# A change to a kernel

A Trainium2 kernel in raw Bass. Each change is traced through the code before it is run; then its result is given, and at the end why.

## The inputs

From the reference program:

~~~python
kernel_name = 'mk_seq_preln_d1_jaxref_r4_7b0c52'
~~~

The reference program's inputs, by name, type and shape:

~~~text
L0_attn_x: float32 [2, 2048, 256]
L0_attn_Wq: float32 [256, 256]
L0_attn_Wk: float32 [256, 256]
L0_attn_Wv: float32 [256, 256]
L0_attn_Wb: float32 [256, 4]
L0_attn_conv_q: float32 [256, 1, 4]
L0_attn_conv_k: float32 [256, 1, 4]
L0_attn_conv_v: float32 [256, 1, 4]
L0_attn_g: float32 [64]
L0_attn_Wo: float32 [256, 256]
L0_ffn_centroids: float32 [8, 256]
L0_ffn_routing_bias: float32 [8]
L0_ffn_Wfc_r: float32 [8, 1024, 256]
L0_ffn_Wproj_r: float32 [8, 256, 1024]
L0_ffn_Wfc_sh: float32 [2, 1024, 256]
L0_ffn_Wproj_sh: float32 [2, 256, 1024]
~~~

## The kernel

This version passes the check below. Parts that the changes do not touch are left out, as marked.

~~~python
from contextlib import ExitStack
import numpy as np
import concourse.bass as bass
from concourse import mybir
ALU = mybir.AluOpType
ACT = mybir.ActivationFunctionType
F32 = mybir.dt.float32
F16 = mybir.dt.float16
I32 = mybir.dt.int32
AX_X = mybir.AxisListType.X
P = 128
BATCH, SEQ, D = 2, 2048, 256
TOK = BATCH * SEQ
NH, HD = 4, 64
# ... lines 15 to 17 left out
DB = D // P
GRP = 512
GT = GRP // P
GROUPS = TOK // GRP
ROUNDS = GROUPS // BATCH
GCH = GRP // CH
LEVELS = 6
FF = 1024
FB = FF // P
N_SH, N_RT, TOPK = 2, 8, 2
# ... lines 28 to 32 left out
CONSTS_MADE = 2 + 2 * BATCH
CONSTS_IN = 16 * 8
ROUTE_IN = 9
PROJ = 4 * DB
PROJ_ORDER = (2, 3, 6, 7, 4, 5, 0, 1)
CONV_ORDER = (2, 3, 4, 5, 0, 1)
XT = 256
SLOTS_A = 16
XB = XT // P
X_TILES = TOK // XT
TTOK = TOK // P
# ... lines 44 to 46 left out
IDX_COLS = R_TILES * XB
# ... lines 48 to 52 left out
FED = 7
FED_ROWS = [row_tile(n, 0) for n in range(FED)]
REST_ROWS = [row_tile(n, 1) for n in range(FED)] + [row_tile(n, h) for n in range(FED, GROUPS) for h in range(GRP // XT)]
EARLY = 5
FINAL = len(REST_ROWS) - EARLY
G_EARLY, G_ROUTED = FED, FED + EARLY
G_FINAL = G_ROUTED + R_TILES
U_EARLY, U_ROUTED = N_SH * FED, N_SH * (FED + EARLY)
U_FINAL = U_ROUTED + R_TILES
PEELED = 8
L_TILES = R_TILES + N_SH * FINAL
# ... lines 64 to 78 left out
class Ring:
    def __init__(self, banks, fills, sem_full, sem_empty):
        self.banks, self.fills = banks, fills
        self.at = {name: i for i, (name, _) in enumerate(fills)}
        self.sem_full, self.sem_empty = sem_full, sem_empty
        self.count = {e: sum(o == e for _, o in fills) for e in sem_empty}
        self.rank = [sum(o == e for _, o in fills[:i]) for i, (_, e) in enumerate(fills)]
    def bank(self, name):
        return self.banks[self.at[name] % len(self.banks)]
    def full(self, n, name):
        return self.sem_full, n * len(self.fills) + self.at[name] + 1
    def empty(self, n, name):
        i = self.at[name]
        e = self.fills[i][1]
        return self.sem_empty[e], n * self.count[e] + self.rank[i] + 1
    def free(self, n, name):
        i = self.at[name]
        if i >= len(self.banks):
            return self.empty(n, self.fills[i - len(self.banks)][0])
        last = [k for k in range(len(self.fills)) if k % len(self.banks) == i % len(self.banks)][-1]
# ... lines 99 to 108 stand in the diff
BACK_FILLS = (
    [("Y1", "act"), ("Z1", "dve")]
    + [(f"{w}{s - (w == 'XT')}", "dve" if w == "Z" else "act") for s in range(2, LEVELS) for w in ("Y", "XT", "Z")]
)
TAIL_FILLS = (
# ... lines 114 to 116 left out
    + [(f"attn{h}", "dve") for h in range(2)]
    + [(f"x2nT{d}", "act") for d in range(DB)]
# ... lines 119 to 126 stand in the diff
    @property
    def routed(self):
        return self.rows is None
    @property
    def i(self):
        return self.g - G_ROUTED
    @property
    def par(self):
        return self.k if self.half is not None else self.g % 2
    @property
    def turn(self):
# ... lines 138 to 144 left out
    def unit(self, e=0):
        if self.routed:
            return self.g + (U_ROUTED - G_ROUTED)
        if self.g < G_ROUTED:
            return N_SH * self.g + e
        return N_SH * (self.g - G_FINAL) + U_FINAL + e
    def unit_par(self, e=0):
        return (self.par + U_ROUTED - G_ROUTED) % 2 if self.routed else self.unit(e) % 2
    def shared(self):
        return self.g // 2 + 1 if self.g < G_ROUTED else (self.g - G_FINAL) // 2 + 1 + (
            sum(g % 2 == self.par for g in range(G_ROUTED)))
    def loaded(self):
        return self.shared() - sum(g % 2 == self.par for g in range(FED))
def fed_tile(n):
    return Tile(n, FED_ROWS[n])
# ... lines 160 to 166 left out
def final_tile(v):
    return Tile(G_FINAL + v, REST_ROWS[EARLY + v])
def late_units(eng, turn, up, down, between=None, spare=None, looped=L_TILES):
# ... lines 170 to 189 left out
    with eng.Fori(PEELED // 2, PEELED // 2 + pairs) as k:
        for j in range(2):
            up(looped_tile(k, j + 1), 0)
            turn(looped_tile(k, j + 2))
            down(looped_tile(k, j), 0)
    for k in range(base + PEELED + 2 * pairs, len(units)):
# ... lines 196 to 209 stand in the diff
SCATTER_LAG = 4
def run_attention(front, back, tail, ahead, down=None, up=None, behind=None, extra=None, lead=False):
    for t in range(GROUPS + 4):
        for slot in range(SLOTS_A):
            own = ((back, t - 2, GROUPS), (tail, t - 3, GROUPS), (front, t - 1, GROUPS), (ahead, t, GROUPS))
            fed = ((down, t - 5, FED), (up, t - 4, FED))
            for stage, n, last in (fed + own if lead else own):
# ... lines 217 to 220 left out
            for stage, n, last in (() if lead else fed):
                if stage and 0 <= n < last:
# ... lines 223 to 229 stand in the diff
    with ctx:
        def sb(name, shape, dt=F32):
            return ctx.enter_context(nc.sbuf_tensor(name, shape, dt))
        def sem(name):
            return ctx.enter_context(nc.semaphore(name))
# ... lines 235 to 238 left out
        W = sb("W", [P, SLOTS * PIECES, 2, PIECE], F16)
# ... lines 240 to 254 left out
        logits = sb("logits", [P, TTOK, N_RT])
# ... lines 256 to 265 left out
        xg, bt, yo, xs, hs = [], [], [], [], []
# ... lines 267 to 272 left out
        at = TABLE_ROOM
# ... lines 274 to 293 left out
        at = CONST_ROOM
# ... lines 295 to 306 left out
        at = 0
        acc, yt = [], []
# ... lines 309 to 319 left out
        Kr = kr_room.rearrange("p (d t) -> p d t", d=DB)
        xn = kr_room.rearrange("p (k d) -> p k d", k=GT)
        KbT = early(DB, GRP)
        sqK = KbT
        hist = [early(3 * DB, TAPS - 1) for _ in range(BATCH)]
        masks = early(LEVELS, P)
        CT = early(LEVELS - 1, GT, P)
        Y, room = carve(arena, CONST_ROOM, (GT, P))
        AT = Y
        XTr, room = carve(arena, room, (GT, P))
        X, QT, VT, KT, Kt, th = ([early(*shape)] for shape in ((GT, P), (DB, GRP), (DB, GRP), (DB, GRP), (GT, D), (DB, GRP)))
        assert arena_used[0] > EP * PIECE
        for rooms, shape in ((X, (GT, P)), (QT, (DB, GRP)), (VT, (DB, GRP)), (KT, (DB, GRP)), (Kt, (GT, D)), (th, (DB, GRP))):
            rooms.append(early(*shape))
# ... lines 334 to 342 left out
        minus_half = early(DB * GCH * BATCH)
# ... lines 344 to 371 left out
        ssq = early(GT * NH)
# ... lines 373 to 375 left out
        ps = ctx.enter_context(nc.psum_tensor("ps", [P, 8, 512], F32))
        const_in = sem("const_in")
        ident_in = sem("ident_in")
        proj_in = sem("proj_in")
        consts_made = sem("consts_made")
# ... lines 381 to 394 left out
        q_edges = sem("q_edges")
        edges_kept = sem("edges_kept")
# ... lines 397 to 402 left out
        silu_done = sem("silu_done")
        squares = sem("squares")
        rnorm = sem("rnorm")
        enorm = sem("enorm")
        kb_ready = sem("kb_ready")
        masked = sem("masked")
# ... lines 409 to 433 left out
        base_in = [sem(f"base_in{b}") for b in range(2)]
# ... lines 435 to 440 left out
        h_low = sem("h_low")
        down_done = sem("down_done")
        y_out = sem("y_out")
        y_stored = [sem(f"y_stored{b}") for b in range(2)]
# ... lines 445 to 464 left out
        y_in = [sem(f"y_in{b}") for b in range(len(SUMS))]
        combined = sem("combined")
        acc_out = sem("acc_out")
        kept = sem("kept")
        passed = sem("passed")
        fr = Ring([ps[:, b, :] for b in (0, 1)], FRONT_FILLS, sem("front_full"),
                  {"act": sem("front_act"), "dve": sem("front_dve")})
        bk = Ring([ps[:, b, :] for b in (2, 3)], BACK_FILLS, sem("back_full"),
                  {"act": sem("back_act"), "dve": sem("back_dve")})
        tl = Ring([ps[:, b, :] for b in (4, 7)], TAIL_FILLS, sem("tail_full"),
                  {"act": sem("tail_act"), "dve": sem("tail_dve")})
# ... lines 476 to 484 stand in the diff
            return ap[(n % BATCH) * SEQ + (n // BATCH) * GRP:(n % BATCH) * SEQ + (n // BATCH + 1) * GRP, :].rearrange(
                "(k p) d -> p k d", p=P)
        def rows_of(ap, t):
            return ap[bass.ds(t * XT, XT), :].rearrange("(k p) d -> p k d", p=P)
        def piece(n, half):
            return W[:, n:n + 1, half, :]
        def weight(slot, k, half, cols):
            if isinstance(slot, int):
# ... lines 493 to 508 left out
        def _(sp):
# ... lines 510 to 556 left out
            for n in range(GROUPS):
# ... lines 558 to 584 left out
                sp.wait_ge(base_ready, n + 1)
                sp.dma_start(tokens(base_d, n), xr).then_inc(tokens_out[b], 16)
                for p in PIECES_AT.get((n, 3), ()):
                    load_piece(p)
            for b in range(BATCH):
                sp.wait_ge(tokens_out[b], 32 * ROUNDS)
# ... lines 591 to 600 left out
            for v in range(EARLY):
                if v + 2 < EARLY:
                    load_tile(early_tile(v + 2))
                for e in range(N_SH):
                    load_before(N_SH * v + e)
                if v + 2 < EARLY:
                    load_base(early_tile(v + 2))
                store_acc(early_tile(v))
# ... lines 609 to 615 stand in the diff
                        sp.dma_start(acc[v], rows_of(acc_d, rows)).then_inc(acc_in[v], 16)
                    src = yt_d[TOPK * XT * rows:TOPK * XT * (rows + 1), :].rearrange("(k p c) d -> p k c d", p=P, c=TOPK)
# ... lines 618 to 623 stand in the diff
            for b in range(2):
                sp.wait_ge(y_stored[b], 16 * (G_ROUTED // 2))
                sp.wait_ge(y_scattered[b], 16 * XB * (R_TILES // 2))
# ... lines 627 to 638 stand in the diff
        @block.gpsimd
        def _(pool):
            pool.memset(ones, 1.0).then_inc(consts_made, 1)
            pool.memset(minus_half, -0.5).then_inc(consts_made, 1)
            for b in range(BATCH):
                pool.memset(hist[b], 0.0).then_inc(consts_made, 1)
                pool.memset(Sd[b], 0.0).then_inc(consts_made, 1)
# ... lines 646 to 653 stand in the diff
                        pool.wait_ge(const_in, CONSTS_IN)
                    if n:
                        pool.wait_ge(*bk.full(n - 1, f"Y{LEVELS - 1}"))
                    for s in range(1, LEVELS):
                        pool.tensor_tensor(CT[:, s - 1], AT, masks[:, s].unsqueeze(1).to_broadcast([P, GT, P]),
                                           ALU.mult).then_inc(masked, 1)
                if slot == 13:
                    pool.wait_ge(*fr.empty(n, "edges"))
                    kept_edges = esq[:, 0:DB * GCH * (b + 1)]
                    pool.tensor_tensor(kept_edges, kept_edges, minus_half[:, 0:DB * GCH * (b + 1)], ALU.pow).then_inc(enorm, 1)
            def back(slot, n, b):
                pass
            def tail(slot, n, b):
# ... lines 667 to 673 stand in the diff
                    pool.wait_ge(stats2, 4 * n + 4)
                    pool.tensor_tensor(rstd2, rstd2, minus_half[:, 0:GT], ALU.pow).then_inc(rstd2_ready, 1)
# ... lines 676 to 678 left out
            def ahead(slot, n, b):
                if slot == 4:
                    pool.wait_ge(stats, 4 * n + 4)
                    pool.tensor_tensor(rstd, rstd, minus_half[:, 0:GT], ALU.pow).then_inc(rstd_ready, 1)
            run_attention(front, back, tail, ahead)
            def gather(t, c, rows):
                pool.indirect_dma_start(
                    out=xg[t.par][:, c], out_offset=None, in_=x2n_d,
                    in_offset=bass.IndirectOffsetOnAxis(ap=rows, axis=0)).then_inc(x_gathered[t.par], 16)
            def gather_static(i):
                t = routed_tile(i)
                pool.wait_ge(x_turned, t.turn - 1)
                for c in range(XB):
                    gather(t, c, idx[:, XB * i + c:XB * i + c + 1])
            def scatter(t, c, rows):
                pool.indirect_dma_start(
                    out=yt_d, out_offset=bass.IndirectOffsetOnAxis(ap=rows, axis=0), in_=yo[t.par][:, c],
                    in_offset=None).then_inc(y_scattered[t.par], 16)
# ... lines 697 to 732 left out
            def load_final(q):
                t = routed_tile(R_TILES + q)
                pool.wait_ge(x_turned, t.turn - 1)
                for c in range(XB):
                    rows = REST_ROWS[EARLY + q // N_SH] * XT + c * P
                    pool.dma_start(xg[t.par][:, c], x2n_d[rows:rows + P, :]).then_inc(x_gathered[t.par], 16)
# ... lines 739 to 743 left out
        def _(act):
            act.wait_ge(consts_made, CONSTS_MADE)
# ... lines 746 to 748 left out
            def put(ring, n, name, dst):
                act.wait_ge(*ring.full(n, name))
                act.copy(dst, ring.bank(name)).then_inc(ring.empty(n, name)[0], 1)
            def front(slot, n, b):
                def silu(m):
                    i = CONV_ORDER.index(m)
# ... lines 755 to 769 stand in the diff
                                   scale=0.5 / (X_SCALE * W_SCALE)).then_inc(fr.empty(n, f"proj{3 * DB + d}")[0], 1)
                if slot == 0:
# ... lines 772 to 775 left out
                    act.copy(pre[:, :, 0:TAPS - 1], hist[b]).then_inc(hist_saved, 1)
                    project(2)
                    project(3)
                if slot == 1:
                    if n >= 2:
                        act.wait_ge(*tl.empty(n - 2, f"ZK{DB - 1}"))
# ... lines 782 to 785 left out
                if slot == 3:
                    if n >= 2:
                        act.wait_ge(v_products, n - 1)
                    project(4)
                if slot == 4:
                    silu(3)
                    project(5)
                    if n >= 2:
# ... lines 794 to 804 stand in the diff
                        put(fr, n, f"KT{d}", KT[b][:, d])
                    silu(0)
                if slot == 8:
                    silu(1)
                    act.wait_ge(silu_done, 3 * DB * (n + 1))
                    act.activation(sqE[:, 0:DB * GCH * (b + 1)].rearrange("p (c t) -> p c t", t=b + 1),
                                   edge(QT[b], b), ACT.Square).then_inc(edge_sq, 1)
                    act.wait_ge(pre_ready, 3 * DB * (n + 1))
                    act.copy(hist[b], pre[:, :, GRP:GRP + TAPS - 1]).then_inc(hist_set, 1)
                if slot == 9:
                    act.wait_ge(*fr.full(n, "AT"))
                    if n:
                        act.wait_ge(*bk.full(n - 1, f"Z{LEVELS - 1}"))
# ... lines 818 to 823 stand in the diff
                    put(fr, n, "X", X[b].rearrange("p k t -> p (k t)"))
            def back(slot, n, b):
                if slot < 10 and slot % 2 == 0:
                    s = slot // 2 + 1
                    put(bk, n, f"Y{s}", Y.rearrange("p k t -> p (k t)"))
                    if s > 1:
                        put(bk, n, f"XT{s - 1}", XTr.rearrange("p k t -> p (k t)"))
            def tail(slot, n, b):
                if slot == 1:
                    act.wait_ge(q_edges, n + 1)
                    for d in range(DB):
                        act.activation(qsqT[:, d], QT[b][:, d], ACT.Square, scale=EPS ** 0.5).then_inc(q_sq, 1)
                if slot == 3:
                    act.wait_ge(o_ready, n + 1)
                    for d in range(DB):
                        act.activation(osqT[:, d], oT[:, d], ACT.Square, scale=HD ** -0.5).then_inc(o_own_sq, 1)
                if slot == 6:
                    act.wait_ge(o_rms, n + 1)
                    act.copy(rms.rearrange("p k (h e) -> p (k h) e", h=NH),
                             oss.unsqueeze(2).to_broadcast([P, GT * NH, HD])).then_inc(rms_spread, 1)
# ... lines 844 to 846 left out
                if slot == 14 and n < FED:
                    act.wait_ge(*tl.empty(n, f"x2nT{DB - 1}"))
# ... lines 849 to 859 left out
            def normalise(n):
                act.wait_ge(nmr_ready, n + 1)
                if n:
                    act.wait_ge(*fr.full(n - 1, "tokK1"))
                    act.wait_ge(*ah.full(n - 1, "xnT1"))
# ... lines 865 to 867 left out
            def ahead(slot, n, b):
                if slot in (10, 11):
                    d = slot - 10
                    act.wait_ge(*ah.full(n, f"xnT{d}"))
                    act.activation(xnT[:, 0, d], ah.bank(f"xnT{d}"), ACT.Copy, scale=X_SCALE).then_inc(xnT_high, 1)
            def behind(slot, t):
                if slot == 11 and 0 <= t - 3 < GROUPS:
# ... lines 875 to 879 left out
            def high(n, b, c):
                act.wait_ge(gelu_done, 4 * n + c + 1)
# ... lines 882 to 889 stand in the diff
                        act.wait_ge(down_done, u - 1)
                    high(u, e, c)
            def split_piece(slot, t):
                for p in range(SH_PIECES):
                    if (slot, t) == SPLIT_AT[p]:
                        act.wait_ge(w_in[p % 2], 16 * (p // 2 + 1))
                        act.activation(piece(p, 0), wstage[:, p % 2:p % 2 + 1, :], ACT.Copy, scale=W_SCALE).then_inc(w_high, 1)
            def split_high(p):
                act.wait_ge(rw_in[p % 2], 16 * (p // 2 + 1))
                if p == 0:
                    act.wait_ge(*fr.full(GROUPS - 1, "X"))
                    act.wait_ge(edges_kept, 2 * GROUPS)
                if p == EP // 2:
                    act.wait_ge(*bk.full(GROUPS - 1, f"Z{LEVELS - 1}"))
                    act.wait_ge(tt_ready, GROUPS)
                    act.wait_ge(masked, (LEVELS - 1) * GROUPS)
                    act.wait_ge(v_products, GROUPS - 1)
                    act.wait_ge(o_ready, GROUPS - 1)
# ... lines 908 to 929 left out
            def unit(n, b):
                gelu(n, 0)
                act.wait_ge(down_done, n - 1)
                for c in range(1, 4):
                    gelu(n, c)
                    high(n, b, c - 1)
                high(n, b, 3)
# ... lines 937 to 949 left out
        def _(pe):
            pe.wait_ge(ident_in, 16)
            def fill(ring, n, name):
                if n or ring.at[name] >= len(ring.banks):
                    pe.wait_ge(*ring.free(n, name))
                return ring.bank(name)
# ... lines 956 to 962 left out
            def turn_out(ring, n, name, src, h):
                to = fill(ring, n, name)
                for k in range(2):
                    for d in range(DB):
                        last = pe.transpose(to[:, k * D + d * P:k * D + (d + 1) * P],
                                            src[:, d, (2 * h + k) * P:(2 * h + k + 1) * P], idt[:])
                last.then_inc(ring.sem_full, 1)
            def head_sums(dst, src):
                for k in range(GT):
                    for d in range(DB):
                        at = k * NH + d * (P // HD)
                        last = pe.matmul(dst[:, at:at + P // HD], src[:, d, k * P:(k + 1) * P], headsel,
                                         start=True, stop=True)
                return last
            def front(slot, n, b):
                def project(m):
                    to = fill(fr, n, f"proj{m}")
                    parts = [(d, hw, hx) for d in range(DB) for hw, hx in ((0, 0), (0, 1), (1, 0))]
                    for q, (d, hw, hx) in enumerate(parts):
                        last = pe.matmul(to, wp[:, hw, d, m * P:(m + 1) * P], xnT[:, hx, d],
                                         start=(q == 0), stop=(q == len(parts) - 1))
                    last.then_inc(fr.sem_full, 1)
                if slot == 0:
# ... lines 986 to 989 left out
                    project(2)
                    project(3)
                if 1 <= slot <= 3:
                    project((6, 7, 4)[slot - 1])
# ... lines 994 to 1009 stand in the diff
                        turn_back(fr, n, f"KT{d}", Kt[b], d)
                if slot == 9:
                    pe.wait_ge(kb_ready, n + 1)
                    to = fill(fr, n, "AT")
                    for k in range(GT):
                        for d in range(DB):
                            last = pe.matmul(to[:, k * P:(k + 1) * P], KT[b][:, d, k * P:(k + 1) * P],
# ... lines 1017 to 1022 stand in the diff
                    for d in range(DB):
                        last = pe.matmul(to[:, d * w:(d + 1) * w], headones, sqE[:, d * w:(d + 1) * w],
                                         start=True, stop=True)
                    last.then_inc(fr.sem_full, 1)
                if slot == 11:
                    pe.wait_ge(x0t_ready, n + 1)
                    by_tile(fr, n, "X", lambda to, k: pe.transpose(to, XTr[:, k], idt[:]))
            def back(slot, n, b):
# ... lines 1031 to 1038 stand in the diff
                        by_tile(bk, n, f"Y{s}", lambda to, k: pe.matmul(to, CT[:, s - 1, k], X[b][:, k], start=True, stop=True))
                        if s > 1:
                            by_tile(bk, n, f"XT{s - 1}", lambda to, k: pe.transpose(to, X[b][:, k], idt[:]))
                    else:
                        pe.wait_ge(*bk.empty(n, f"Y{s}"))
                        if s > 1:
                            pe.wait_ge(*bk.empty(n, f"XT{s - 1}"))
                        by_tile(bk, n, f"Z{s}", lambda to, k: pe.matmul(to, XTr[:, k], Y[:, k], start=True, stop=True))
            def tail(slot, n, b):
# ... lines 1048 to 1054 left out
                if slot == 1:
# ... lines 1056 to 1058 left out
                    for d in range(DB):
                        own = qk[:, d].rearrange("p c t -> p (c t)") if b else qk[:, d, :, 0]
                        last = pe.matmul(to[:, 0:GCH * w], ones, own, start=(d == 0), stop=(d == DB - 1))
                    last.then_inc(tl.sem_full, 1)
# ... lines 1063 to 1094 left out
            def ahead(slot, n, b):
# ... lines 1096 to 1109 left out
            def up_pair(n, c, slots, x_halves):
                for f in range(2):
                    cols = slice((2 * c + f) * P, (2 * c + f + 1) * P)
                    parts = [(d, hw, hx) for d in range(DB) for hw, hx in ((0, 0), (0, 1), (1, 0))]
                    for k, slot in enumerate(slots):
                        for q, (d, hw, hx) in enumerate(parts):
                            last = pe.matmul(up_bank(n, c)[:, f * XT + k * P:f * XT + (k + 1) * P], weight(slot, d, hw, cols),
                                             x_halves[:, hx, d, k * P:(k + 1) * P], start=(q == 0), stop=(q == len(parts) - 1))
                last.then_inc(up_done, 1)
            def down_part(b, c, slot):
                parts = [(f, hh, hw) for f in range(FB) for hh, hw in ((0, 0), (0, 1), (1, 0))]
                for q, (f, hh, hw) in enumerate(parts):
                    cols = slice(f % 4 * D, (f % 4 + 1) * D)
                    last = pe.matmul(down_bank(b)[:, c * D:(c + 1) * D], hs[b][:, hh, f, c * P:(c + 1) * P],
# ... lines 1124 to 1144 stand in the diff
                    if c == XB - 1:
                        last.then_inc(down_done, 1)
            def rank_rows():
                pe.wait_ge(kept, 1)
# ... lines 1149 to 1153 left out
            run_attention(front, back, tail, ahead, down=down_piece, up=up_piece, lead=True)
            def table(c):
                pe.wait_ge(lanes_hot, LANES_HOT * (c + 1))
                pe.wait_ge(cols_hot, c + 1)
                for q in range(TTOK):
                    last = pe.matmul(rank_bank[:, 0:2 * IDX_COLS].rearrange("p (a n) -> p a n", a=2), scr["laneh"][:, q], scr["colh"][:, :, q],
                                     start=(c == 0 and q == 0), stop=(c == TOPK - 1 and q == TTOK - 1))
# ... lines 1161 to 1166 stand in the diff
                    for c in range(XB):
                        last = pe.transpose(turn_bank[:, d * XT + c * P:d * XT + (c + 1) * P],
                                            xg[t.par][:, c, d * P:(d + 1) * P], idt[:])
                last.then_inc(x_turned, 1)
            def slot_of(t, e):
                if t.routed:
                    return pe.value_load(eid[0:1, bass.ds(XB * t.i + e, 1)], min_val=0, max_val=(SLOTS - 1) * PIECES)
# ... lines 1174 to 1177 left out
            def up(t, e):
                n = t.unit(e)
                if t.routed and isinstance(t.g, int) and t.i == 0:
                    pe.wait_ge(routed, 1 + N_SH)
# ... lines 1182 to 1185 left out
                pe.wait_ge(x_low, t.turn + 1)
                for c in range(4):
                    pe.wait_ge(h_low, 4 * n + (c - 3))
# ... lines 1189 to 1208 left out
        def _(dve):
# ... lines 1210 to 1236 left out
            def front(slot, n, b):
                def convolve(m):
                    i = CONV_ORDER.index(m)
                    at = 3 * DB * (TAPS - 1) * n + (TAPS - 1) * i
                    dve.wait_ge(*fr.empty(n, f"proj{m}"))
# ... lines 1242 to 1252 left out
                if slot == 5:
                    convolve(5)
# ... lines 1255 to 1261 stand in the diff
                if slot == 6:
                    convolve(0)
                if slot == 7:
                    convolve(1)
                if slot == 8:
                    dve.wait_ge(*fr.empty(n, f"proj{PROJ - 1}"))
                    dve.wait_ge(*fr.empty(n, f"KT{DB - 1}"))
                    dve.scalar_tensor_tensor(KbT, th[b], 1.0, KT[b], ALU.add, ALU.mult).then_inc(kb_ready, 1)
                    dve.wait_ge(silu_done, 3 * DB * n + 2 * DB)
                    dve.scalar_tensor_tensor(vE[b][:, :, 0:b + 1], edge(th[b], b), 1.0, edge(VT[b], b),
                                             ALU.add, ALU.mult).then_inc(edges_kept, 1)
                    dve.wait_ge(kb_ready, n + 1)
                    dve.tensor_copy(kE[b][:, :, 0:b + 1], edge(KbT, b)).then_inc(edges_kept, 1)
                if slot == 9:
                    dve.wait_ge(at_kept, n + 1)
                    dve.tensor_tensor(XTr, fr.bank("AT").rearrange("p (k t) -> p k t", k=GT),
# ... lines 1278 to 1290 stand in the diff
                    dve.tensor_tensor(flat(X[b]), flat(X[b]), bk.bank(f"Z{s}"), ALU.add).then_inc(bk.empty(n, f"Z{s}")[0], 1)
                    if s == LEVELS - 1:
                        dve.wait_ge(*bk.empty(n, f"Z{s}"))
                        dve.scalar_tensor_tensor(X[b], X[b], 3.0, minus2i.unsqueeze(1).to_broadcast([P, GT, P]),
                                                 ALU.mult, ALU.add).then_inc(tt_ready, 1)
            def tail(slot, n, b):
# ... lines 1297 to 1299 left out
                if slot == 0:
                    if n:
                        dve.wait_ge(*tl.full(n - 1, "corr"))
                    dve.wait_ge(q_edges, n + 1)
                    dve.tensor_tensor(qk[:, :, :, 0:e], chunks(QT[b])[:, :, :, 0:e], chunks(KT[b])[:, :, :, 0:e],
                                      ALU.mult).then_inc(qk_ready, 1)
                    dve.wait_ge(edges_kept, 2 * n + 2)
# ... lines 1307 to 1309 left out
                    for d in range(DB):
                        name = f"ZK{d}"
                        dve.wait_ge(*tl.full(n, name))
                        if n and d == 0:
                            dve.wait_ge(v_products, n)
                        dve.scalar_tensor_tensor(ZB[:, d], th[b][:, d], 1.0, tl.bank(name),
                                                 ALU.add, ALU.mult).then_inc(tl.empty(n, name)[0], 1)
                    dve.wait_ge(*tl.empty(n, f"ZK{DB - 1}"))
# ... lines 1318 to 1320 left out
                if slot == 2:
                    dve.tensor_copy(Sd[b][:, :, 0:1], Sd[b][:, :, GCH:GCH + 1]).then_inc(carry, 1)
                    dve.wait_ge(products, n + 1)
# ... lines 1324 to 1329 stand in the diff
                    dve.wait_ge(one_minus, 2 * n + 2)
                    dve.wait_ge(carry, n + 1)
# ... lines 1332 to 1338 left out
                    own = wu[:, :, :, 0:e]
                    four = lambda a: a[:, :, 0:e].rearrange("p (d c) t -> p d c t", d=DB)
                    dve.tensor_tensor(own, four(kE[b]), before.to_broadcast([P, DB, GCH, e]), ALU.mult).then_inc(edge_u, 1)
                    dve.wait_ge(edge_u, at + 2)
                    dve.tensor_tensor(own, four(vE[b]), own, ALU.subtract).then_inc(edge_u, 1)
                    dve.wait_ge(edge_u, at + 3)
                    dve.wait_ge(*tl.full(n, "corr"))
                    w = 1 if b == 0 else BATCH + 1
                    sums = tl.bank("corr")[:, 0:GCH * w].rearrange("p (c t) -> p c t", t=w).unsqueeze(1)
# ... lines 1348 to 1372 left out
                if slot == 8:
                    dve.wait_ge(xr_in[b], 16 * (it + 1))
                    for h in range(2):
                        name = f"attn{h}"
                        dve.wait_ge(*tl.full(n, name))
                        part = xr[:, 2 * h:2 * h + 2].rearrange("p k d -> p (k d)")
# ... lines 1379 to 1394 left out
            def ahead(slot, n, b):
# ... lines 1396 to 1407 left out
            def low(n, b, c):
                dve.wait_ge(h_high, 4 * n + c + 1)
                hi, lo = (hs[b][:, q, 2 * c:2 * c + 2].rearrange("p f t -> p (f t)") for q in range(2))
                dve.scalar_tensor_tensor(lo, up_bank(n, c), H_SCALE, hi, ALU.mult, ALU.subtract).then_inc(h_low, 1)
            def y_shared(t, e):
                n, b = t.unit(e), t.unit_par(e)
                dve.wait_ge(down_done, n + 1)
                if e == 0:
                    dve.wait_ge(base_in[t.par], 16 * t.shared())
                    if G_FINAL <= t.g < G_FINAL + 2:
                        dve.wait_ge(y_scattered[t.par], 16 * XB * (R_TILES // 2))
                    elif t.g >= 2:
                        dve.wait_ge(y_stored[t.par], 16 * t.stores)
                else:
                    dve.wait_ge(y_out, n)
                flat = lambda a: a.rearrange("p k d -> p (k d)")
# ... lines 1424 to 1435 stand in the diff
                        dve.wait_ge(w_high, p + 1)
                        dve.scalar_tensor_tensor(piece(p, 1), wstage[:, p % 2:p % 2 + 1, :], W_SCALE, piece(p, 0),
# ... lines 1438 to 1456 left out
            def router(part):
                if part == 0:
                    dve.wait_ge(*tl.empty(GROUPS - 1, "logits"))
# ... lines 1460 to 1468 left out
                if part == 1:
# ... lines 1470 to 1478 left out
                    full, halves = r["ends"][:, 0:N_RT], r["ends"][:, N_RT:2 * N_RT]
# ... lines 1480 to 1505 left out
                if part in (3, 4):
# ... lines 1507 to 1509 left out
                    own = r["colf"][:, c].unsqueeze(2).to_broadcast([P, TTOK, IDX_COLS])
# ... lines 1511 to 1518 left out
                if part == 5:
# ... lines 1520 to 1527 left out
                    for e in range(N_SH):
                        own = eid[:, IDX_COLS:XB * L_TILES].rearrange("p (v e c) -> p v e c", e=N_SH, c=XB)[:, :, e]
# ... lines 1530 to 1538 left out
                    then(dve.tensor_scalar(r["empty"], r["partrow"], 0.5, None, ALU.is_lt))
# ... lines 1540 to 1566 left out
            def x_low_half(t):
                dve.wait_ge(x_high, t.turn + 1)
# ... lines 1569 to 1579 left out
            def combine(s):
                kind, v = s
                at = SUMS.index(s)
# ... lines 1583 to 1588 stand in the diff
                dve.wait_ge(y_in[at], 16)
                for c in range(TOPK):
                    for k in range(XB):
                        t = XB * sum_rows(s) + k
                        if c and not k:
                            dve.wait_ge(combined, XB * (TOPK * at + c))
                        dve.scalar_tensor_tensor(sums[:, k], yt[at][:, k, c], wtop[:, c, t:t + 1], sums[:, k],
                                                 ALU.mult, ALU.add).then_inc(combined, 1)
            def y_of(t, e):
                n, b = t.unit(e), t.unit_par(e)
                if not t.routed:
                    y_shared(t, e)
                    return
# ... lines 1602 to 1614 stand in the diff
                if isinstance(t.g, int) and t.i < 2:
                    dve.wait_ge(y_stored[t.par], 16 * (G_ROUTED // 2))
                else:
                    dve.wait_ge(y_scattered[t.par], 16 * XB * t.scatters)
                dve.tensor_scalar(yo[t.par].rearrange("p k d -> p (k d)"), down_bank(b),
                                  1.0 / (H_SCALE * W_SCALE), None, ALU.mult).then_inc(y_out, 1)
# ... lines 1621 to 1635 left out
    before = np.stack([(i[:, None] < i[None, :]), np.ones((P, P))], axis=1).astype(np.float32)
# ... lines 1637 to 1677 left out
~~~

## The check

Each version is built for the chip and then run in the instruction-level simulator with its race detector on. The run must end, and the outputs must be finite and agree with the reference within bounds. A version can fail by a data race, a semaphore race, a deadlock, NaN or inf, wrong values, a read of memory that it has not written, or a refusal by the build. The simulator fills memory that was never written with NaN and refuses most reads of bytes that still belong to an earlier tile.

## Change 1, to the kernel above

~~~diff
--- before.py
+++ after.py
@@ -99,10 +99,8 @@
         e = self.fills[last][1]
         return self.sem_empty[e], n * self.count[e] - (self.count[e] - self.rank[last] - 1)
 FRONT_FILLS = (
-    [(f"proj{m}", "act") for m in PROJ_ORDER[:7]]
-    + [("ssq", "act")]
+    [(f"proj{m}", "act") for m in PROJ_ORDER]
     + [(f"tokK{h}", "dve") for h in range(2)]
-    + [(f"proj{PROJ_ORDER[7]}", "act")]
     + [(f"KT{d}", "act") for d in range(DB)]
     + [("AT", "dve"), ("edges", "act"), ("X", "act")]
 )
@@ -119,8 +117,15 @@
     + [("logits", "dve")]
 )
 AHEAD_FILLS = [(f"xnT{d}", "dve") for d in range(DB)]
-DOWN_SLOTS = {1: (0, 0), 3: (0, 1), 5: (1, 0), 6: (1, 1)}
-UP_SLOT = SLOTS_A - 4 * N_SH
+DOWN_SLOTS = {1: ((0, 0),), 3: ((0, 1),), 5: ((1, 0),), 6: ((1, 1),)}
+DOWN_SLOTS_TAIL = {1: ((0, 0), (0, 1)), 5: ((1, 0),), 6: ((1, 1),)}
+Y_SLOTS = {3: 0, 6: 1}
+UP_SLOTS = {SLOTS_A - 4 * N_SH + 4 * e + c: ((e, c),) for e in range(N_SH) for c in range(4)}
+UP_SLOTS_TAIL = {2: ((0, 0), (0, 1)), 3: ((0, 2), (0, 3)), 8: ((1, 0),), 9: ((1, 1),), 10: ((1, 2),), 11: ((1, 3),)}
+def downs(slot, n):
+    return (DOWN_SLOTS_TAIL if n == FED - 2 else DOWN_SLOTS).get(slot, ())
+def ups(slot, n):
+    return (UP_SLOTS_TAIL if n == FED - 1 else UP_SLOTS).get(slot, ())
 class Tile:
     def __init__(self, g, rows=None, k=None, half=None):
         self.g, self.rows, self.k, self.half = g, rows, k, half
@@ -196,14 +201,11 @@
         step(k)
 ACC_ROWS = FED_ROWS + REST_ROWS[:EARLY]
 assert G_ROUTED % 2 == 0 and R_TILES % 2 == 0
-SUM_UNITS = range(2, N_SH * FINAL + 1)
-PER_SUM = G_ROUTED // (len(SUM_UNITS) - 1)
-assert PER_SUM * (len(SUM_UNITS) - 1) == G_ROUTED
-def sums_at(u):
-    own = [("final", u // N_SH - 1)] if u % N_SH == 0 else []
-    kept = range(PER_SUM * (u - 2), min(PER_SUM * (u - 1), G_ROUTED))
-    return own + [("acc", q) for q in kept]
-SUMS = [s for u in SUM_UNITS for s in sums_at(u)]
+SUMS_AT = {2: [("acc", 0), ("acc", 1), ("final", 0)], 3: [("acc", 2), ("acc", 3)], 4: [("acc", 4), ("acc", 5), ("final", 1)],
+           5: [("acc", 6), ("acc", 7), ("ahead", 3)], 6: [("acc", 8), ("acc", 9), ("final", 2)], 7: [("acc", 10), ("acc", 11)]}
+SUM_UNITS = range(2, N_SH * FINAL)
+SUMS = [s for u in SUM_UNITS for s in SUMS_AT[u]]
+assert FINAL == 4 and G_ROUTED == 12 and len(SUMS) == FINAL + G_ROUTED
 def sum_rows(s):
     kind, q = s
     return ACC_ROWS[q] if kind == "acc" else REST_ROWS[EARLY + q]
@@ -223,7 +225,7 @@
                     stage(slot, n, n % BATCH)
             if extra:
                 extra(slot, t)
-SPLIT_AT = [(8, 1), (9, 1), (13, 1), (14, 1), (8, 2), (9, 2), (13, 2), (14, 2)]
+SPLIT_AT = [(12, 1), (12, 1), (13, 1), (12, 2), (12, 2), (13, 2), (12, 3), (13, 3)]
 def build(nc, x, w_proj, conv_w, g_col, w_o, cent, bias, w_ffn,
           ident, lvl_masks, eye2, head_sel, head_ones, block_tri, row_iota, tile_iota, pref, lane_iota, col_iota, tok_base, part_iota, out):
     ctx = ExitStack()
@@ -476,9 +478,9 @@
         ah = Ring([ps[:, 7, :]], AHEAD_FILLS, sem("ahead_full"), {"dve": sem("ahead_dve")})
         rank_bank = ps[:, 7, :]
         turn_bank = ps[:, 4, :]
-        assert XB == 2 and SLOTS_A - UP_SLOT == 4 * N_SH
+        assert XB == 2
         def up_bank(n, c):
-            return ps[:, 5 + c % 2, :] if isinstance(n, int) and n < U_EARLY else ps[:, c, :]
+            return ps[:, 5 + c % 2, :] if isinstance(n, int) and n < U_EARLY - N_SH else ps[:, c, :]
         def down_bank(b):
             return ps[:, 5 + b, :]
         def tokens(ap, n):
@@ -609,7 +611,7 @@
             for v in range(2):
                 load_base(final_tile(v))
             def load_sums(u):
-                for s in sums_at(u):
+                for s in SUMS_AT[u]:
                     kind, v = s
                     rows, at = sum_rows(s), SUMS.index(s)
                     if kind == "acc":
@@ -618,6 +620,10 @@
                     sp.dma_start(yt[at], src).then_inc(y_in[at], 16)
             def store_sums(s):
                 kind, v = s
+                if kind == "ahead":
+                    sp.wait_ge(y_out, final_tile(v).unit(N_SH - 1) + 1)
+                    sp.dma_start(rows_of(out, sum_rows(s)), yo[final_tile(v).par]).then_inc(y_stored[final_tile(v).par], 16)
+                    return
                 sums, done = (acc[v], acc_out) if kind == "acc" else (yo[final_tile(v).par], y_stored[final_tile(v).par])
                 sp.wait_ge(combined, XB * TOPK * (SUMS.index(s) + 1))
                 sp.dma_start(rows_of(out, sum_rows(s)), sums).then_inc(done, 16)
@@ -627,12 +633,14 @@
             for u in SUM_UNITS[:2]:
                 load_sums(u)
             for u in SUM_UNITS:
-                for s in sums_at(u):
-                    store_sums(s)
+                for s in SUMS_AT[u]:
+                    if s[0] != "ahead":
+                        store_sums(s)
                 if u + 2 in SUM_UNITS:
                     load_sums(u + 2)
                 if u % N_SH == 0 and u // N_SH + 1 < FINAL:
                     load_base(final_tile(u // N_SH + 1))
+            store_sums(("ahead", FINAL - 1))
             sp.wait_ge(acc_out, 16 * len(ACC_ROWS))
             for b in range(2):
                 sp.wait_ge(y_stored[b], 16 * (G_ROUTED + FINAL) // 2)
@@ -646,8 +654,10 @@
             pool.wait_ge(consts_made, CONSTS_MADE)
             def front(slot, n, b):
                 if slot == 5:
-                    pool.wait_ge(*fr.empty(n, "ssq"))
-                    pool.tensor_tensor(ssq, ssq, minus_half[:, 0:GT * NH], ALU.pow).then_inc(rnorm, 1)
+                    for h in range(2):
+                        part = ssq[:, 2 * NH * h:2 * NH * (h + 1)]
+                        pool.wait_ge(squares, 4 * NH * n + 2 * NH * (h + 1))
+                        pool.tensor_tensor(part, part, minus_half[:, 0:2 * NH], ALU.pow).then_inc(rnorm, 1)
                 if slot == 9:
                     pool.wait_ge(at_kept, n + 1)
                     if not n:
@@ -667,7 +677,7 @@
                 if slot == 0:
                     pool.wait_ge(*tl.empty(n, f"ZK{DB - 1}"))
                     pool.tensor_tensor(prod[:, 1], ZB, VT[b], ALU.mult).then_inc(v_products, 1)
-                if slot == 6:
+                if slot == 5:
                     pool.wait_ge(*tl.empty(n, "oss"))
                     pool.tensor_tensor(oss, oss, minus_half[:, 0:GT * NH], ALU.pow).then_inc(o_rms, 1)
                 if slot == 9:
@@ -755,15 +765,17 @@
                     act.wait_ge(conv_step, 3 * DB * (TAPS - 1) * n + (TAPS - 1) * (i + 1))
                     at = conv_at(m, b)
                     act.activation(at, at, ACT.Silu).then_inc(silu_done, 1)
-                    if m in (2, 3):
-                        act.wait_ge(silu_done, 3 * DB * n + i + 1)
-                        act.activation(sqK[:, m - DB], at, ACT.Square).then_inc(squares, 1)
                 def project(m):
                     act.wait_ge(*fr.full(n, f"proj{m}"))
                     act.activation(pre[:, m, TAPS - 1:], fr.bank(f"proj{m}"), ACT.Copy,
                                    scale=1.0 / (X_SCALE * W_SCALE)).then_inc(pre_ready, 1)
                     act.activation(conv_at(m, b), fr.bank(f"proj{m}"), ACT.Copy,
                                    scale=cw_down[:, m:m + 1]).then_inc(fr.empty(n, f"proj{m}")[0], 1)
+                def key_squares(h):
+                    act.wait_ge(*fr.full(n, f"tokK{h}"))
+                    for g in range(2 * NH):
+                        act.activation(sqK[:, h, g * HD:(g + 1) * HD], fr.bank(f"tokK{h}")[:, g * HD:(g + 1) * HD], ACT.Square,
+                                       accum_out=ssq[:, 2 * NH * h + g:2 * NH * h + g + 1]).then_inc(squares, 1)
                 def gate(d):
                     act.wait_ge(*fr.full(n, f"proj{3 * DB + d}"))
                     act.activation(th[b][:, d], fr.bank(f"proj{3 * DB + d}"), ACT.Tanh,
@@ -794,11 +806,11 @@
                         act.wait_ge(o_ready, n - 1)
                     project(0)
                 if slot == 5:
-                    act.wait_ge(*fr.full(n, "ssq"))
-                    act.copy(ssq, fr.bank("ssq")[:, 0:GT * NH]).then_inc(fr.empty(n, "ssq")[0], 1)
+                    project(1)
+                    for h in range(2):
+                        key_squares(h)
                     silu(4)
                 if slot == 6:
-                    project(1)
                     silu(5)
                 if slot == 7:
                     for d in range(DB):
@@ -818,6 +830,8 @@
                     act.copy(AT.rearrange("p k t -> p (k t)"), fr.bank("AT")).then_inc(at_kept, 1)
                 if slot == 10:
                     act.wait_ge(*fr.full(n, "edges"))
+                    if n:
+                        act.wait_ge(q_edges, n)
                     kept_edges = DB * GCH * (b + 1)
                     act.copy(esq[:, 0:kept_edges], fr.bank("edges")[:, 0:kept_edges]).then_inc(fr.empty(n, "edges")[0], 1)
                 if slot == 11:
@@ -882,8 +896,7 @@
                 act.activation(hs[b][:, 0, 2 * c:2 * c + 2].rearrange("p f t -> p (f t)"), up_bank(n, c),
                                ACT.Copy, scale=H_SCALE).then_inc(h_high, 1)
             def up_piece(slot, n, b):
-                if slot >= UP_SLOT:
-                    e, c = divmod(slot - UP_SLOT, 4)
+                for e, c in ups(slot, n):
                     u = N_SH * n + e
                     gelu(u, c)
                     if c == 0 and u >= 2:
@@ -994,16 +1007,11 @@
                 if slot == 4:
                     project(5)
                     project(0)
-                    if not n:
-                        pe.wait_ge(const_in, CONSTS_IN)
-                        pe.wait_ge(consts_made, CONSTS_MADE)
-                    pe.wait_ge(squares, DB * (n + 1))
-                    head_sums(fill(fr, n, "ssq"), sqK).then_inc(fr.sem_full, 1)
                 if slot == 5:
-                    turn_out(fr, n, "tokK0", Kr, 0)
-                if slot == 6:
-                    turn_out(fr, n, "tokK1", Kr, 1)
                     project(1)
+                    pe.wait_ge(silu_done, 3 * DB * n + DB)
+                    for h in range(2):
+                        turn_out(fr, n, f"tokK{h}", Kr, h)
                 if slot == 7:
                     pe.wait_ge(*fr.empty(n, "tokK1"))
                     for d in range(DB):
@@ -1017,6 +1025,9 @@
                                              KbT[:, d, k * P:(k + 1) * P], start=(d == 0), stop=(d == DB - 1))
                     last.then_inc(fr.sem_full, 1)
                 if slot == 10:
+                    if not n:
+                        pe.wait_ge(const_in, CONSTS_IN)
+                        pe.wait_ge(consts_made, CONSTS_MADE)
                     pe.wait_ge(edge_sq, n + 1)
                     to = fill(fr, n, "edges")
                     w = GCH * (b + 1)
@@ -1031,8 +1042,8 @@
                 if slot < 10:
                     s = slot // 2 + 1
                     if slot % 2 == 0:
+                        pe.wait_ge(masked, (LEVELS - 1) * n + s)
                         if s == 1:
-                            pe.wait_ge(masked, (LEVELS - 1) * (n + 1))
                             pe.wait_ge(*fr.empty(n, "X"))
                         else:
                             pe.wait_ge(*bk.empty(n, f"Z{s - 1}"))
@@ -1124,21 +1135,26 @@
                                      weight(slot, DB + f // 4, hw, cols), start=(q == 0), stop=(q == len(parts) - 1))
                 return last
             def up_piece(slot, n, b):
-                if slot >= UP_SLOT:
-                    e, c = divmod(slot - UP_SLOT, 4)
+                for e, c in ups(slot, n):
                     u = N_SH * n + e
-                    if slot == UP_SLOT:
+                    if (e, c) == (0, 0):
                         if not n:
                             pe.wait_ge(w_split, SH_PIECES)
                         pe.wait_ge(fed_low, n + 1)
-                    if e == 0 and c < 2 and n:
+                    if n == FED - 1:
+                        if e == 0:
+                            ring, kept_act, kept_dve = (fr, "X", "AT") if c < 2 else (bk, f"XT{LEVELS - 2}", f"Z{LEVELS - 1}")
+                            pe.wait_ge(*ring.empty(GROUPS - 1, kept_act))
+                            pe.wait_ge(*ring.empty(GROUPS - 1, kept_dve))
+                        else:
+                            pe.wait_ge(h_low, 4 * (u - 1) + c + 1)
+                    elif e == 0 and c < 2 and n:
                         pe.wait_ge(y_out, N_SH * (n - 1) + c + 1)
                     elif 4 * u + c >= 2:
                         pe.wait_ge(h_low, 4 * u + c - 1)
                     up_part(u, c, e, xs[n % 2])
             def down_piece(slot, n, b):
-                if slot in DOWN_SLOTS:
-                    e, c = DOWN_SLOTS[slot]
+                for e, c in downs(slot, n):
                     if c == 0:
                         pe.wait_ge(h_low, 4 * N_SH * n + 4 + 3 + e)
                     last = down_part(e, c, e)
@@ -1161,6 +1177,8 @@
                 last.then_inc(table_done, 1)
             def turn(t):
                 pe.wait_ge(*x_there(t))
+                if isinstance(t.g, int) and not t.turn:
+                    pe.wait_ge(*tl.empty(GROUPS - 1, "logits"))
                 if not isinstance(t.g, int) or t.turn:
                     pe.wait_ge(x_low, t.turn)
                 for d in range(DB):
@@ -1255,7 +1273,7 @@
                 if slot in (5, 6):
                     h = slot - 5
                     name = f"tokK{h}"
-                    dve.wait_ge(rnorm, n + 1)
+                    dve.wait_ge(rnorm, 2 * n + h + 1)
                     dve.wait_ge(*fr.full(n, name))
                     dve.tensor_tensor(heads(Kt[b][:, 2 * h:2 * h + 2]), bank_heads(fr.bank(name)),
                                       by_head(ssq[:, 2 * NH * h:2 * NH * (h + 1)]), ALU.mult).then_inc(fr.empty(n, name)[0], 1)
@@ -1278,13 +1296,13 @@
                                       masks[:, 0].unsqueeze(1).to_broadcast([P, GT, P]), ALU.mult).then_inc(fr.empty(n, "AT")[0], 1)
                     dve.wait_ge(*fr.empty(n, "AT"))
                     dve.tensor_tensor(XTr, XTr, idt[:].unsqueeze(1).to_broadcast([P, GT, P]), ALU.add).then_inc(x0t_ready, 1)
-                if slot == 14:
+            def flat(a):
+                return a.rearrange("p k t -> p (k t)")
+            def back(slot, n, b):
+                if slot == 6:
                     dve.wait_ge(enorm, n + 1)
                     rn = esq[:, 0:DB * GCH * (b + 1)].rearrange("p (c t) -> p c t", t=b + 1)
                     dve.tensor_tensor(edge(QT[b], b), edge(QT[b], b), rn, ALU.mult).then_inc(q_edges, 1)
-            def flat(a):
-                return a.rearrange("p k t -> p (k t)")
-            def back(slot, n, b):
                 if slot < 10 and slot % 2:
                     s = slot // 2 + 1
                     dve.wait_ge(*bk.full(n, f"Z{s}"))
@@ -1324,6 +1342,7 @@
                     dve.wait_ge(v_products, n + 1)
                     dve.tensor_reduce(PR.rearrange("p a d c -> p (a d c)"),
                                       prod.rearrange("p a d (c t) -> p (a d c) t", t=CH), AX_X, ALU.add).then_inc(chunk_sums, 1)
+                if slot == 3:
                     dve.wait_ge(chunk_sums, n + 1)
                     dve.tensor_scalar(PR[:, 0], PR[:, 0], -0.5, 1.0, ALU.mult, ALU.add).then_inc(one_minus, 1)
                     dve.tensor_scalar(PR[:, 1], PR[:, 1], 0.5, None, ALU.mult).then_inc(one_minus, 1)
@@ -1424,12 +1443,11 @@
                 dve.scalar_tensor_tensor(flat(yo[t.par]), down_bank(b), 1.0 / (H_SCALE * W_SCALE),
                                          flat(bt[t.par] if e == 0 else yo[t.par]), ALU.mult, ALU.add).then_inc(y_out, 1)
             def up_piece(slot, n, b):
-                if slot >= UP_SLOT:
-                    e, c = divmod(slot - UP_SLOT, 4)
+                for e, c in ups(slot, n):
                     low(N_SH * n + e, e, c)
             def down_piece(slot, n, b):
-                if slot in DOWN_SLOTS and DOWN_SLOTS[slot][1] == XB - 1:
-                    y_shared(fed_tile(n), DOWN_SLOTS[slot][0])
+                if slot in Y_SLOTS:
+                    y_shared(fed_tile(n), Y_SLOTS[slot])
             def split_piece(slot, t):
                 for p in range(SH_PIECES):
                     if (slot, t) == SPLIT_AT[p]:
@@ -1583,6 +1601,9 @@
                 if kind == "acc":
                     dve.wait_ge(acc_in[v], 16)
                     sums = acc[v]
+                elif kind == "ahead":
+                    dve.wait_ge(base_in[final_tile(v).par], 16 * final_tile(v).shared())
+                    sums = bt[final_tile(v).par]
                 else:
                     dve.wait_ge(y_out, final_tile(v).unit(N_SH - 1) + 1)
                     sums = yo[final_tile(v).par]
@@ -1602,13 +1623,16 @@
                 if isinstance(t.g, int) and t.i >= R_TILES:
                     u = t.i - R_TILES
                     v, e = divmod(u, N_SH)
-                    y_shared(final_tile(v), e)
                     if u == SUM_UNITS[0]:
                         dve.wait_ge(tops_ready, TOPK)
-                    for s in sums_at(u) if u in SUM_UNITS else ():
-                        combine(s)
-                    if u == N_SH * FINAL - 1:
-                        for s in sums_at(u + 1):
+                    for s in SUMS_AT.get(u, ()):
+                        if s[0] == "acc":
+                            combine(s)
+                    if u == N_SH * (FINAL - 1):
+                        dve.wait_ge(combined, XB * TOPK * (SUMS.index(("ahead", FINAL - 1)) + 1))
+                    y_shared(final_tile(v), e)
+                    for s in SUMS_AT.get(u, ()):
+                        if s[0] != "acc":
                             combine(s)
                     return
                 dve.wait_ge(down_done, n + 1)
~~~

### Trace

1. Hunks in order.
 - FRONT_FILLS: "ssq" dropped, proj1 before tokK; banks 0 and 1, 16 fills become 15.
 - DOWN_SLOTS, UP_SLOTS and their TAIL forms, `downs`, `ups`, `Y_SLOTS`: placement of the fed units.
 - SUMS_AT: an "ahead" sum on bt; `combined`, `y_in`, `y_stored`.
 - SPLIT_AT: later slots; `wstage`, `w_high`.
 - `up_bank`: units 12 and 13 go to banks 0 to 3.
 - SP: `load_sums`, `store_sums`, a last "ahead" store.
 - Pool: `ssq` pow in two halves (`squares`, `rnorm`); tail pow on `oss` from slot 6 to 5.
 - ScalarE: `key_squares` with `accum_out` into `ssq`; project(1) in slot 5; a `q_edges` wait before `esq`.
 - PE: no ssq matmul; tokK in slot 5; constant waits move to slot 10; the `masked` wait becomes one per level; waits in `up_piece` and `turn`.
 - VectorE: the `rnorm` count, `q_edges` moved to back slot 6, a new slot 3 split, and the order of combines.

2. Front ring. Indices are now proj 2,3,6,7,4,5,0,1 at 0 to 7, tokK0/1 at 8/9, KT0/1 at 10/11, AT 12, edges 13, X 14. Does an odd count break reuse across groups? `free` for index 0 picks the last k with the same parity, 14 (X, bank 0, rank 11 of 12), giving 12n. Index 1 picks 13 (edges, bank 1, rank 10), giving 12n-1. ScalarE empties in the order 2,3,6,7,4,5,0,1,KT0,KT1,edges,X, which is the fill order. VectorE empties tokK0, tokK1, AT. The counts hold.

3. New `ssq`. `turn_out` puts token tile 2h+k at columns k*256, so chunk g of 64 columns is k=g//4, head g%4, and lands in column 8h+g=(2h+k)*4+head, as before. `squares` rises 16 per group; Pool waits 16n+8(h+1), which is exact. VectorE waits `rnorm` 2n+h+1, so its read of a tokK bank follows the ScalarE reads of that bank. While ScalarE reads tokK1 (bank 1), VectorE reads tokK0 (bank 0): different banks, which the Trainium skill on PSUM allows. PE overwrites bank 0 with KT0 only after VectorE's empty of tokK0.

4. `sqK` is `KbT`. Does the later square overwrite keys still in use? At slot 9 of group n-1 ScalarE waited `fr.full(n-1, "AT")`, the last PE read. VectorE writes `KbT` in slot 8 after `rnorm` 2n+2, thus after all squares. PE reads `Kr` after `silu_done` 6n+2, and silu 2 and 3 are the first two in CONV_ORDER. This closes.

5. `q_edges`. Group n now has it at t=n+2, back slot 6; the first readers are in tail n at t=n+3, slots 0 and 1, both waiting `q_edges` n+1. `esq` is rewritten by group n in slot 10 at t=n+1, after `act.wait_ge(q_edges, n)`, which VectorE gives in slot 6 of the same t. No cycle and no overwrite. One side effect: the VectorE wait on `enorm` no longer stands at front slot 14, so Pool's slot 13 work has its consumer only in back slot 6.

6. The `masked` wait. Before, PE waited `(LEVELS - 1) * (n + 1)` at s==1, all five masks. Now it waits `(LEVELS - 1) * n + s`: for n=0, 1 at s=1, 2 at s=2, up to 5. Each count covers the CT plane that `CT[:, s - 1, k]` reads, so PE's own operand is safe. What else did the removed wait protect? Pool's five instructions read `AT`: `pool.tensor_tensor(CT[:, s - 1], AT, masks[:, s]...)`. The allocation says `AT = Y`. ScalarE writes those bytes in back slot 0: `put(bk, n, f"Y{s}", Y.rearrange(...))`, and `put` waits only `ring.full(n, name)`.

7. Trace n=0. At t=1 slot 9 Pool, after `at_kept` 1, issues masks s=1 to 5, raising `masked` to 1..5. At t=2 slot 0 PE waits `masked` 1 and `fr.empty(0, "X")`, writes Y1 in bank 2 and raises `back_full`. ScalarE then copies bank 2 over Y, the bytes of `AT`. Pool's instructions for s=2 to 5 have no stated completion before that copy.

8. Does another chain order them? `fr.empty(0, "X")` comes from PE's X transpose, which waits `x0t_ready`, which follows `at_kept`; none passes Pool's masks. Pool's next signal is `enorm` in slot 13; its consumer is VectorE back slot 6 at t=2, after ScalarE's slots 0, 2 and 4. Pool's tail does not run for n=0 until t=3, so its unprinted lines cannot help this group. Pool's ahead at t=1 is slot 4, before the masks; its next is t=2 slot 4. ScalarE's back code holds no `masked` wait (only `split_high` does, much later). The old PE wait was the only edge from Pool's reads of `AT` to the copy of Y1. Here a Pool read and a ScalarE write of the same SBUF bytes are unordered. Pool could well have finished in time, as several slots lie between, so values may come out right; the order is still missing.

9. The remaining places. Pool tail slot 5 waits `tl.empty(n, "oss")`; the emptying slot is left out, so a cycle with VectorE's `rnorm` wait cannot be ruled out from the print, nor shown. VectorE slot 3 feeds `o_ready`, which ScalarE awaits in tail slot 3.

10. Units 12 and 13 run at t=10, where front (last t=8) and back (last t=9) are over; PE waits on both readers of banks 0 to 3, then `h_low` 4*12+c+1 for unit 13. ScalarE waits `down_done` 11 and 12, given in slots 1 and 6 of t=10, before its writes in slots 2 and 8. SUMS has 12+3+1=16 entries. At u=5 "ahead" is combined after y_shared, at u=6 VectorE waits for `combined` of it before reading bt, in index order. SPLIT_AT ends at t=3, before `w_split` is needed at t=4; where SP reloads `wstage` is left out.

11. Ranking: the lost edge in steps 6 to 8 is on every schedule and is met first at t=2, group 0. The unseen `oss` slot is only a possibility. The forecast is a data race on the bytes shared by `AT` and `Y`, between Pool's mask reads and ScalarE's Y1 copy. What could spare it is a detector that looks only at actual overlap in time.

Verdict before the run: it fails with a data race (chance of passing: 10 in 100).

### Result

The version failed with a data race.

~~~text
RaceCondition: Single-core race (core 0)
WRITE(W) without proper synchronization with prior op READ(W) which is Pool instruction #20, but this WRITE is only synchronized with Pool instructions through #16.
Prior Instruction I-367 :  PL TensorTensor out=[dt.float32@W_set+19254:[[40960, 128], [1, 512]]] in=[dt.float32@W_set+39936:[[40960, 128], [1, 512]], dt.float32@W_set+17078:[[40960, 128], [0, 4], [1, 128]]] op=AluOpType.mult  update:S[masked]++1
Current Instruction I-903 : ACT TensorCopy wait:S[back_full]>=1 out=[dt.float32@W_set+39936:[[40960, 128], [1, 512]]] in=[dt.float32@ps_set+1024:[[4096, 128], [1, 512]]]  update:S[back_act]++1
~~~

## Trying a fix

Steps 6 to 8 found it: Pool #20, reading `W_set+39936` as `AT`, against ScalarE's Y1 copy there; PE's `masked` 1 carries only Pool #16. ScalarE must await all five masks; placed there, the wait leaves PE's per-level start intact.

~~~diff
--- before.py
+++ after.py
@@ -840,4 +840,6 @@
                 if slot < 10 and slot % 2 == 0:
                     s = slot // 2 + 1
+                    if s == 1:
+                        act.wait_ge(masked, (LEVELS - 1) * (n + 1))
                     put(bk, n, f"Y{s}", Y.rearrange("p k t -> p (k t)"))
                     if s > 1:
~~~

The copy of Y1 now follows all five mask reads of its group, and later Y copies follow it on ScalarE. The masks need only `at_kept` n+1 and the previous group's Y5, both earlier, so no cycle appears. Group n+1's increments need a later `at_kept`, so the count is safe. The remaining risk is a second fault in left-out lines, above all around the moved `oss` step or the new sums. Chance of passing: 82 in 100.

The patched version passed the check.

The pass confirms the missing order; the patched version was not run on a chip. The patch cures the race. Three claims are too wide. "must await" is false: PE's former wait ordered the same copy. "per-level start intact" holds for Y1 alone: Z1 waits for `bk.empty(n, "Y1")`, so later levels follow all five masks. Masks need "only" two things is false too: group 0 waits for `const_in`.

## Why change 1 failed

The deciding rule, from the Trainium skill's overview, is that engines run independently and order each other only through semaphores. Before the change, PE's wait for `(LEVELS - 1) * (n + 1)` stood ahead of the Y1 matmul, and so ahead of ScalarE's copy. A chip has the same missing order: a late Pool read would take Y1 data into `CT`. Whether that happens was not run.

The trace in hindsight. The forecast was right, and steps 6 to 8 decided it: the removed count also guarded Pool's reads of `AT`, and no other printed chain did.

Left-out lines or a guess carried step 9, on the `oss` slot and `o_ready`; step 10, on the `wstage` reload; and step 8's "could well have finished in time". The patched version keeps the `oss` and `wstage` changes and its run ended within bounds, so the doubts of steps 9 and 10 are closed for the check. Whether Pool's reads finish in time without the order stays open.

To carry over. When a wait for all of a producer's instructions is split into one count per consumer step, check which buffers the producer was still reading, under every alias, and who overwrites them after the smaller count.
